# A change to a kernel

A Trainium2 kernel in raw Bass. Each change is traced through the code before it is run; then its result is given, and at the end why.

## The inputs

The reference program's inputs, by name, type and shape:

~~~text
x: float32 [4, 512, 256]
ctx_1024: float32 [4, 512, 256]
g_xattn: float32 [1]
g_ffn: float32 [1]
L0_xattn_Wq: float32 [256, 256]
L0_xattn_bq: float32 [256]
L0_xattn_Wk: float32 [256, 256]
L0_xattn_bk: float32 [256]
L0_xattn_Wv: float32 [256, 256]
L0_xattn_bv: float32 [256]
L0_xattn_Wo: float32 [256, 256]
L0_xattn_bo: float32 [256]
L0_ffn_w_router: float32 [256, 8]
L0_ffn_fc1_w: float32 [8, 256, 512]
L0_ffn_fc2_w: float32 [8, 256, 256]
L0_ffn_gate_w: float32 [256, 512]
L0_ffn_up_w: float32 [256, 512]
L0_ffn_down_w: float32 [512, 256]
~~~

## The kernel

This version passes the check below. Parts that the changes do not touch are left out, as marked.

~~~python
from contextlib import ExitStack
import concourse.bass as bass
from concourse import mybir
P = 128
ALU = mybir.AluOpType
ACT = mybir.ActivationFunctionType
AX = mybir.AxisListType
F32 = mybir.dt.float32
BF16 = mybir.dt.bfloat16
U32 = mybir.dt.uint32
I32 = mybir.dt.int32
def flamingo_layer(nc, x, ctxT, g_xattn, g_ffn, WqT, bq, WkT, bk, WvT, bv, WoT, bo,
                   w_router, fc1_w, fc2_w, gate_w, up_w, down_w, out):
    B, S, D = x.shape
    H = 16
    DK = D // H
    T = B * S
    NT = T // P
    TB = S // P
    DC = D // P
    E = fc1_w.shape[0]
# ... lines 22 to 25 left out
    G = 4
    NG = H // G
# ... lines 28 to 31 left out
    KS = TERMS * DK
    KM = KS + 2
    VW = 2 * DK
    VS = DK + 1
    VROW = (H - 1) * VS + VW
    SLOTS = (2 * T + E * (P - 1)) // P
    UN = 3
    assert SLOTS % UN == 0
    PASSES = SLOTS // UN
    EPS = 1e-5
    q_scr = nc.dram_tensor("q_parts", (B, 3, D, S), BF16, kind="Internal").ap()
    k_scr = nc.dram_tensor("k_parts", (B, 3, D, S), BF16, kind="Internal").ap()
# ... lines 44 to 46 left out
    DT = D + 2
    slot_x = nc.dram_tensor("slot_x", (ROWS, DT), F32, kind="Internal").ap()
    token_y = nc.dram_tensor("token_y", (2 * T + SLOTS * P, D), F32, kind="Internal").ap()
    with ExitStack() as stack:
        def sb(name, shape, dt=F32):
            return stack.enter_context(nc.sbuf_tensor(name, shape, dt))
        def sem(name):
            return stack.enter_context(nc.semaphore(name))
        def sems(name, n):
            return [sem(f"{name}{i}") for i in range(n)]
        ident = sb("ident", [P, P])
        before = sb("before", [P, P])
        ones = sb("ones", [P, P])
        W = {n: sb(f"w_{n}", [P, DC, D]) for n in "qkvo"}
        wr = sb("wr", [P, DC, E])
        wgate = sb("wgate", [P, DC, ISH])
        wup = sb("wup", [P, DC, ISH])
        wdown = sb("wdown", [P, IC, D])
# ... lines 65 to 71 stand in the diff
        tg = sb("tg", [P, 2])
        X = sb("X", [P, NT, D])
        CH = sb("CH", [P, NT, DT])
        ZERO = sb("ZERO", [P, DT])
# ... lines 76 to 84 left out
        PS = stack.enter_context(nc.psum_tensor("PS", [P, 8, 512], F32))
        fc1 = R3[:, :].rearrange("p (c e n) -> p c e n", c=DC, e=E)
        XN = R2[:, 0:2048].rearrange("p (s t d) -> p s t d", s=2, t=TB)
        XNT = R2[:, 2048:4096].rearrange("p (s c n) -> p s c n", s=2, c=DC)
        CT = R2[:, 4096:6144].rearrange("p (s c n) -> p s c n", s=2, c=DC)
        REST = R3[:, 0:2048].rearrange("p (j n) -> p j n", j=4)
        QP = R3[:, 5120:8192].bitcast(BF16).rearrange("p (j a n) -> p j a n", j=4, a=3)
        QS = [R1[:, 1024 * g:1024 * (g + 1)].bitcast(BF16).rearrange("p (h n) -> p h n", h=G) for g in range(NG)]
        KST = [R1[:, 4096 + 1024 * g:4096 + 1024 * (g + 1)].bitcast(BF16).rearrange("p (h n) -> p h n", h=G)
               for g in range(NG)]
        PT = R2[:, :].rearrange("p (k h n) -> p k h n", k=TB, h=G)
        VA = R4[:, 0:NT * VROW].rearrange("p (t w) -> p t w", t=NT)
        OT = [R4[:, NT * VROW + 512 * i:NT * VROW + 512 * (i + 1)] for i in range(2)]
# ... lines 98 to 100 left out
        CTT = R4[:, 0:2048].rearrange("p (s c n) -> p s c n", s=2, c=DC)
        H2T = R1[:, 0:4096].rearrange("p (c n) -> p c n", c=DC)
        SG = R2[:, 4096:5120].rearrange("p (s n) -> p s n", s=2)
        HS = R1[:, 4096:8192].rearrange("p (s c n) -> p s c n", s=2, c=IC)
        XG = R4[:, 3072:3072 + UN * DT].rearrange("p (s d) -> p s d", s=UN)
        XGT = R4[:, 768:1536].rearrange("p (s d) -> p s d", s=UN)
        HE = R4[:, 1536:2304].rearrange("p (s d) -> p s d", s=UN)
        HET = R4[:, 2304:3072].rearrange("p (s d) -> p s d", s=UN)
# ... lines 109 to 140 left out
        w_in = {n: sem(f"w_in_{n}") for n in ("q", "k", "v", "o", "router", "shared", "fc1", "fc2", "bias", "small")}
        x_in = sems("x_in", B)
        ct_in = sems("ct_in", 2)
        const_ready, consts = sem("const_ready"), sem("consts")
        scaled = sem("scaled")
        ln_stats, ln_mv, ln_ve, ln_rstd = sem("ln_stats"), sem("ln_mv"), sem("ln_ve"), sem("ln_rstd")
        xn_ready, xt_done, xnt_ready = sem("xn_ready"), sem("xt_done"), sem("xnt_ready")
        qk_done, v_done = sem("qk_done"), sem("v_done")
        wq_scaled = sem("wq_scaled")
        q1_ready, q2_ready, q3_ready = (sem(n) for n in ("q1_ready", "q2_ready", "q3_ready"))
# ... lines 151 to 156 stand in the diff
        smax_done, max_ready = sem("smax_done"), sem("max_ready")
        mt_done, m1_ready, m2_ready = sem("mt_done"), sem("m1_ready"), sem("m2_ready")
        m_in = sems("m_in", 2)
        st_done, exp_done, pv_done, ot_ready = sem("st_done"), sem("exp_done"), sem("pv_done"), sem("ot_ready")
        ot_t, rden_ready, ctx_ready = sem("ot_t"), sem("rden_ready"), sem("ctx_ready")
        ct_t, wo_done, x1_ready = (sem(n) for n in ("ct_t", "wo_done", "x1_ready"))
        ctt_ready, h2t_ready = sems("ctt_ready", DC), sems("h2t_ready", DC)
        tg_bo_ready, x_biased = sem("tg_bo_ready"), sem("x_biased")
        h2_ready, h2_t, lg_done, lg_ready = (sem(n) for n in ("h2_ready", "h2_t", "lg_done", "lg_ready"))
        dve_route, chosen, ranked, placed = sem("dve_route"), sem("chosen"), sem("ranked"), sem("placed")
        counted, table_ready, gap_ready, exp_sc = sem("counted"), sem("table_ready"), sem("gap_ready"), sem("exp_sc")
        tokens_in, token_of, dest_ready, combined = (sem(n) for n in ("tokens_in", "token_of", "dest_ready", "combined"))
        zero_ready, zero_out, padded, scattered = sem("zero_ready"), sem("zero_out"), sem("padded"), sem("scattered")
        gu_done, silu_ready, hs_ready, down_done, base_ready = (sem(n) for n in ("gu_done", "silu_ready", "hs_ready", "down_done", "base_ready"))
        xg_in = sems("xg_in", UN)
        xg_t, xgt_ready, h1_done, se_ready, he_ready, he1 = (sem(n) for n in ("xg_t", "xgt_ready", "h1_done", "se_ready", "he_ready", "he1"))
        he_t, het_ready, y_done, y_ready = (sem(n) for n in ("he_t", "het_ready", "y_done", "y_ready"))
        y_out = sems("y_out", UN)
        ga_in = sems("ga_in", B)
        tile_ready, out_done = sem("tile_ready"), sem("out_done")
# ... lines 177 to 190 left out
        EARLY_V = ((0, 0, 0, 0), (0, 0, 0, 0), (0, 0, 0, 0), (1, 1, 1, 1))
        EARLY_J = ((0, 0, 0, 0), (0, 0, 0, 0), (2, 2, 2, 2), (2, 2, 3, 3))
        def smax_schedule(i, kt):
            s = 4 * i + 6 + kt
# ... lines 195 to 213 left out
        def qk_bank(b, j):
            return 2 + j if b < B - 1 or j < 2 else j - 2
        def smax_bank(n):
            if n < 7:
                return (7, 6)[n % 2]
            if n < 12:
                return (7, 1)[n % 2]
            return (6, 4, 5)[n % 3] if n < EARLY else 3 + n % 3
# ... lines 222 to 229 stand in the diff
        def _(sp):
            sp.dma_start(CT[:, 0, :, :], ctxT[:, 0:S].rearrange("(c p) n -> p c n", p=P)).then_inc(ct_in[0], 16)
# ... lines 232 to 239 stand in the diff
                    dst = k_scr if j < 2 else q_scr
                    sp.wait_ge(q3_ready, 4 * b + j + 1)
                    sp.dma_start(dst[b, :, (j % 2) * P:(j % 2 + 1) * P, :].rearrange("a p n -> p a n"), QP[:, j, :, :])\
                      .then_inc(qp_out[j], 16)
# ... lines 244 to 246 left out
            def load_group(i):
                b, g = divmod(i, NG)
                if i >= NG:
                    sp.wait_ge(st_done, G * TB * (i - NG + 1))
                rows = slice(g * G * DK, (g + 1) * G * DK)
                for t in range(TERMS):
                    sp.dma_start(QS[g][t * DK:(t + 1) * DK, :, :],
                                 q_scr[b, Q_PART[t], rows, :].rearrange("(h d) n -> d h n", h=G)).then_inc(ld_group[g], 16)
                    sp.dma_start(KST[g][t * DK:(t + 1) * DK, :, :],
                                 k_scr[b, K_PART[t], rows, :].rearrange("(h d) n -> d h n", h=G)).then_inc(ld_group[g], 16)
            def load_max(i):
                for part, s in ((0, m1_ready), (1, m2_ready)):
                    sp.wait_ge(s, i + 1)
                    sp.dma_start(QS[i % NG][KS + part:KS + part + 1, :, :].rearrange("p h n -> p (h n)"),
# ... lines 261 to 272 left out
            for i in range(GROUPS):
# ... lines 274 to 277 left out
                if i == 1:
                    for t_, src in ((wgate, gate_w), (wup, up_w), (wdown, down_w)):
                        sp.dma_start(t_[:, :, :], src.rearrange("(c p) n -> p c n", p=P)).then_inc(w_in["shared"], 16)
                    sp.dma_start(wr[:, :, :], w_router.rearrange("(c p) n -> p c n", p=P)).then_inc(w_in["router"], 16)
                if 2 <= i < 2 + E // 2:
                    e = slice(2 * (i - 2), 2 * (i - 1))
                    for c in range(DC):
                        sp.dma_start(fc1[:, c, e, :], fc1_w[e, c * P:(c + 1) * P, :].rearrange("e p n -> p e n"))\
                          .then_inc(w_in["fc1"], 16)
                    for c in range(IE // P):
                        sp.dma_start(fc2[:, c, e, :], fc2_w[e, c * P:(c + 1) * P, :].rearrange("e p n -> p e n"))\
                          .then_inc(w_in["fc2"], 16)
# ... lines 290 to 322 left out
            for n in range(NT // 2):
# ... lines 324 to 328 left out
                sp.dma_start(out[b, 2 * h * P:2 * (h + 1) * P, :].rearrange("(t p) d -> p t d", p=P),
                             X[:, 2 * n:2 * n + 2, :]).then_inc(out_done, 16)
            sp.wait_ge(out_done, 16 * (NT // 2))
        @block.gpsimd
        def _(pool):
            nc.gpsimd.memset(ident[:, :], 0.0).then_inc(const_ready, 1)
            nc.gpsimd.memset(before[:, :], 1.0).then_inc(const_ready, 1)
            nc.gpsimd.memset(ones[:, :], 1.0).then_inc(consts, 1)
            nc.gpsimd.memset(minus_half[:, :], -0.5).then_inc(consts, 1)
            nc.gpsimd.memset(ZERO[:, 0:D], 0.0).then_inc(zero_ready, 1)
            nc.gpsimd.memset(ZERO[:, D:D + 1], 16.0 * T).then_inc(zero_ready, 1)
            nc.gpsimd.memset(ZERO[:, D + 1:DT], -1.0).then_inc(zero_ready, 1)
            nc.gpsimd.iota(spill[:, :], [[P, SLOTS]], base=2 * T, channel_multiplier=1,
                           allow_small_or_imprecise_dtypes=True).then_inc(tokens_in, 1)
            nc.gpsimd.iota(CH[:, :, D], [[2 * P, NT]], base=0, channel_multiplier=2,
# ... lines 344 to 358 left out
            nc.gpsimd.memset(VA[:, :, :], 1.0).then_inc(va_ones, 1)
            pool.wait_ge(consts, 2)
            pool.wait_ge(va_ones, 1)
            def rstd_first(b):
                pool.wait_ge(ln_ve, b + 1)
                sl = slice(b * TB, (b + 1) * TB)
                nc.gpsimd.tensor_tensor(rstd[:, sl], var_eps[:, sl], minus_half[:, sl], ALU.pow).then_inc(ln_rstd, 1)
            def third_part(b, j):
                pool.wait_ge(q2_ready, 4 * b + j + 1)
# ... lines 368 to 382 stand in the diff
                nc.gpsimd.tensor_tensor(rstd[:, sl], var_eps[:, sl], minus_half[:, sl], ALU.pow).then_inc(ln_rstd, 1)
            def scatter(b):
                pool.wait_ge(tokens_in, 2)
                pool.wait_ge(placed, b + 1)
# ... lines 387 to 390 left out
            pool.wait_ge(xn_ready, NT)
            pool.wait_ge(tg_bo_ready, 1)
            for t in range(NT):
                nc.gpsimd.tensor_tensor(X[:, t, :], X[:, t, :], tg_bo[:, :], ALU.add).then_inc(x_biased, 1)
# ... lines 395 to 402 left out
                pool.wait_ge(y_ready, j + 1)
                nc.gpsimd.indirect_dma_start(token_y, bass.IndirectOffsetOnAxis(ap=dest[:, j:j + 1], axis=0),
                                             YE[:, j % UN, :], None).then_inc(y_out[j % UN], 16)
        @block.scalar
# ... lines 407 to 418 stand in the diff
            act.wait_ge(w_in["q"], 16)
            for c in range(DC):
                nc.scalar.activation(W["q"][:, c, :], W["q"][:, c, :], ACT.Copy, scale=0.25).then_inc(wq_scaled, 1)
            def xnt_copy(b):
                if b >= 2:
                    act.wait_ge(qk_done, 4 * (b - 1))
                for c in range(DC):
                    act.wait_ge(xt_done, 2 * b + c + 1)
                    nc.scalar.copy(XNT[:, b % 2, c, :], PS[:, c, :]).then_inc(xnt_ready, 1)
            def bias_of(j):
                return bias_sc[:, 1 - j // 2, j % 2:j % 2 + 1]
            def first_part(b, j):
                act.wait_ge(qk_done, 4 * b + j + 1)
                if b:
                    act.wait_ge(qp_out[j], 16 * b)
                nc.scalar.activation(QP[:, j, 0, :], PS[:, qk_bank(b, j), :], ACT.Identity, bias=bias_of(j),
                                     scale=1.0).then_inc(q1_ready, 1)
            def second_part(b, j):
                act.wait_ge(rest_ready, 4 * b + j + 1)
                nc.scalar.copy(QP[:, j, 1, :], REST[:, j, :]).then_inc(q2_ready, 1)
            def m_first(i):
                act.wait_ge(mt_done, i + 1)
# ... lines 441 to 463 stand in the diff
                if i >= 2:
                    act.wait_ge(ot_t, i - 1)
                nc.scalar.copy(OT[i % 2], PS[:, 6, :]).then_inc(ot_ready, 1)
            def ctt_first(b):
# ... lines 468 to 470 left out
                nc.scalar.copy(ctt(b, 0), PS[:, bank("ctx_t", b, 0), :]).then_inc(ctt_ready[0], 1)
            def h2t_first(b):
                act.wait_ge(h2_t, 2 * b + 1)
                nc.scalar.copy(H2T[:, 0, b * S:(b + 1) * S], PS[:, bank("h2_t", b, 0), :]).then_inc(h2t_ready[0], 1)
            for i in range(GROUPS):
                for kt in range(TB):
                    for j in range(G):
                        act.wait_ge(st_done, G * (TB * i + kt) + j + 1)
                        if i:
                            act.wait_ge(pv_done, TB * (i - 1) + kt + 1)
                        nc.scalar.activation(PT[:, kt, j, :], PS[:, (G * (TB * i + kt) + j) % 3, :], ACT.Exp).then_inc(exp_done, 1)
                        n = TB * i + kt - TAIL
# ... lines 483 to 488 left out
                        if j == 2 and kt == 0 and i:
                            out_copy(i - 1)
                        if j == 2 and kt == 2 and i + 1 < GROUPS:
                            m_first(i + 1)
# ... lines 493 to 514 left out
            nc.scalar.copy(XGT[:, 0, :], PS[:, 0, 0:D]).then_inc(xgt_ready, 1)
            def hidden_copy(j, u):
                act.wait_ge(he_t, j + 1)
                nc.scalar.copy(HET[:, u, :], PS[:, 4, 0:IE]).then_inc(het_ready, 1)
            def slot_acts(it, u, first, last):
# ... lines 520 to 523 left out
                if not (last and u == UN - 1):
                    act.wait_ge(xg_t, j + 2)
                    nc.scalar.copy(XGT[:, (u + 1) % UN, :], PS[:, 0, 0:D]).then_inc(xgt_ready, 1)
# ... lines 527 to 534 left out
        def _(dve):
            def layernorm(b, n0):
                sl = slice(b * TB, (b + 1) * TB)
                for t in range(TB):
                    nc.vector.bn_stats(stats[:, b * TB + t, :], X[:, b * TB + t, :]).then_inc(ln_stats, 1)
                dve.wait_ge(ln_stats, 4 * (n0 + b + 1))
                for t in range(TB):
                    nc.vector.bn_aggr(mv[:, b * TB + t, :], stats[:, b * TB + t, :]).then_inc(ln_mv, 1)
                dve.wait_ge(ln_mv, 4 * (n0 + b + 1))
                nc.vector.tensor_scalar(var_eps[:, sl], mv[:, sl, 1], EPS, None, ALU.add).then_inc(ln_ve, 1)
            def normalise(b, n0, dst, ready):
                dve.wait_ge(ln_rstd, n0 + b + 1)
                for t in range(TB):
                    tt = b * TB + t
                    nc.vector.tensor_scalar(dst(t), X[:, tt, :], mv[:, tt, 0:1], rstd[:, tt:tt + 1],
                                            ALU.subtract, ALU.mult).then_inc(ready, 1)
            def one_max(n):
# ... lines 552 to 556 left out
                nc.vector.tensor_reduce(nmax[:, i % 2, j * TB + qt:j * TB + qt + 1], PS[:, smax_bank(n), :], AX.X,
                                        ALU.max, negate=True).then_inc(max_ready, 1)
            early = iter(range(EARLY))
            def early_max(count):
                for _ in range(count):
                    one_max(next(early))
            def m_second(i):
                dve.wait_ge(m1_ready, i + 1)
                nc.vector.tensor_tensor(mparts[:, i % 2, 1, :], PS[0:G * TB, 7, 0:P], mparts[:, i % 2, 0, :],
                                        ALU.subtract).then_inc(m2_ready, 1)
            def rest(b, j):
                dve.wait_ge(q1_ready, 4 * b + j + 1)
                if b:
                    dve.wait_ge(q3_ready, 4 * (b - 1) + j + 1)
# ... lines 571 to 612 stand in the diff
                    one_max(TB * s + qt)
            def denominators(i):
                dve.wait_ge(ot_t, i + 1)
                if i >= 2:
                    dve.wait_ge(ctx_ready, i - 1)
                o = PS[:, 7, :].rearrange("p (q h w) -> p q h w", q=TB, h=G)
                nc.vector.reciprocal(rden[:, i % 2, :, :], o[:, :, :, DK]).then_inc(rden_ready, 1)
            def head_out(i):
                b, g = divmod(i, NG)
                dve.wait_ge(rden_ready, i + 1)
                o = PS[:, 7, :].rearrange("p (q h w) -> p q h w", q=TB, h=G)
                nc.vector.tensor_tensor(
# ... lines 625 to 633 stand in the diff
                    dve.wait_ge(wo_done, 2 * (b - 1))
                nc.vector.tensor_copy(ctt(b, 1), PS[:, bank("ctx_t", b, 1), :]).then_inc(ctt_ready[1], 1)
            def residual(b):
                dve.wait_ge(x_biased, TB * (b + 1))
                for h in range(2):
                    dve.wait_ge(wo_done, 2 * b + h + 1)
                    tt = slice(b * TB + 2 * h, b * TB + 2 * h + 2)
                    nc.vector.scalar_tensor_tensor(out=X[:, tt, :], in0=PS[:, bank("wo", b, h), :].rearrange("p (t d) -> p t d", t=2),
                                                   scalar=tg[:, 0:1], in1=X[:, tt, :], op0=ALU.mult, op1=ALU.add)\
                        .then_inc(x1_ready, 1)
            def statistics(b):
                dve.wait_ge(x1_ready, 2 * b + 2)
                layernorm(b, B)
            def h2t_second(b):
                dve.wait_ge(h2_t, 2 * b + 2)
                dve.wait_ge(st_done, G * TB * (GROUPS - 1 + b // 2))
                nc.vector.tensor_copy(H2T[:, 1, b * S:(b + 1) * S], PS[:, bank("h2_t", b, 1), :]).then_inc(h2t_ready[1], 1)
# ... lines 651 to 654 left out
            def hidden(b, c):
# ... lines 656 to 659 left out
                nc.vector.tensor_tensor(HS[:, b % 2, c, :], SG[:, n % 2, :], PS[:, gu_bank(n, 1), :], ALU.mult)\
                    .then_inc(hs_ready, 1)
            def shared_out(b, h):
                dve.wait_ge(down_done, 2 * b + h + 1)
                tt = slice(b * TB + 2 * h, b * TB + 2 * h + 2)
                nc.vector.scalar_tensor_tensor(out=X[:, tt, :], in0=PS[:, 6 + h, :].rearrange("p (t d) -> p t d", t=2),
                                               scalar=tg[:, 1:2], in1=X[:, tt, :], op0=ALU.mult, op1=ALU.add)\
# ... lines 667 to 705 left out
            def tabulate():
# ... lines 707 to 710 left out
                nc.vector.tensor_tensor(pad[:, :], PS[0:1, bank("count", 0), 0:E], ecap[0:1, :], ALU.add).then_inc(table_ready, 1)
                step(nc.vector.tensor_reduce(tl[:, 0, :], cnt_gt[:, :, :], AX.X, ALU.add))
                src = 0
                for n, d in enumerate((1, 2, 4)):
# ... lines 715 to 717 left out
                    src = to
# ... lines 719 to 721 left out
                many([nc.vector.tensor_tensor(ge[0:1, 1, :, :], ge[0:1, 0, :, :],
                                              hop[:, :].unsqueeze(1).to_broadcast([1, SLOTS, E]), ALU.mult),
                      nc.vector.tensor_reduce(eidf[:, :], ge[:, 0, :, :], AX.X, ALU.add)])
                step(nc.vector.tensor_reduce(rowf[:, :], ge[0:1, 1, :, :], AX.X, ALU.add))
                nc.vector.scalar_tensor_tensor(out=row[:, :], in0=io40[0:1, :], scalar=float(P), in1=rowf[:, :],
                                               op0=ALU.mult, op1=ALU.add).then_inc(table_ready, 1)
# ... lines 728 to 748 left out
                    statistics(2)
            def normalised(b):
                normalise(b, B, lambda t: CH[:, b * TB + t, 0:D], h2_ready)
            dve.wait_ge(consts, 9)
# ... lines 753 to 758 stand in the diff
                        if i:
                            n = TB * kt + qt - OUT_AT
                            if n == 0:
                                denominators(i - 1)
                            elif n == 1:
                                head_out(i - 1)
                        if TB * kt + qt == M2_AT and i + 1 < GROUPS:
                            m_second(i + 1)
                    tail(TB * i + kt - TAIL)
# ... lines 768 to 807 left out
            def slot_result(it, u):
                dve.wait_ge(y_done, it * UN + u + 1)
                wait(dve, y_out[u], it * 16)
                nc.vector.tensor_copy(YE[:, u, :], PS[:, 5 + u, 0:D]).then_inc(y_ready, 1)
            def destination(j):
                u = j % UN
                dve.wait_ge(xg_in[u], 16 * (j // UN + 1))
                nc.vector.scalar_tensor_tensor(out=destf[:, j:j + 1], in0=XG[:, u, D + 1:DT], scalar=eidf[:, j:j + 1],
                                               in1=XG[:, u, D:D + 1], op0=ALU.not_equal, op1=ALU.add).then_inc(token_of, 1)
# ... lines 817 to 820 left out
            for j in range(SLOTS):
# ... lines 822 to 824 left out
                nc.vector.tensor_tensor(HE[:, u, :], SE[:, u, :], PS[:, 1 + u, IE:I2], ALU.mult).then_inc(he_ready, 1)
# ... lines 826 to 833 left out
            def combine(t):
                dve.wait_ge(ga_in[t // TB], 16)
                dve.wait_ge(base_ready, 2 * min(t // TB + 1, B - 1))
                nc.vector.scalar_tensor_tensor(out=X[:, t, :], in0=GA[:, t, 0, :], scalar=scg[:, 0, t:t + 1],
                                               in1=X[:, t, :], op0=ALU.mult, op1=ALU.add).then_inc(combined, 1)
                dve.wait_ge(combined, t + 1)
                nc.vector.scalar_tensor_tensor(out=X[:, t, :], in0=GA[:, t, 1, :], scalar=scg[:, 1, t:t + 1],
                                               in1=X[:, t, :], op0=ALU.mult, op1=ALU.add).then_inc(tile_ready, 1)
# ... lines 842 to 856 left out
        def _(pe):
            mm = nc.tensor.matmul
            pe.wait_ge(consts, 1)
            for _ in range(WARM):
                mm(PS[:, 7, 0:P], ones[:, :], ones[:, :], start=True, stop=True)
            pe.wait_ge(consts, 3)
            def rows_transpose(b):
                for c in range(DC):
# ... lines 865 to 871 stand in the diff
            def scores_for_max(n):
                s, qt = divmod(n, TB)
                i, j = divmod(s, G)
# ... lines 875 to 886 stand in the diff
                    pe.wait_ge(rest_ready, 4 * (B - 1) + 2)
                wait(pe, max_ready, max_user(n))
                mm(PS[:, smax_bank(n), :], QS[g][0:KS, j, qt * P:(qt + 1) * P], KST[g][0:KS, j, :],
# ... lines 890 to 895 stand in the diff
            early = iter(range(EARLY))
# ... lines 897 to 943 stand in the diff
                pe.wait_ge(exp_done, G * (TB * i + kt + 1))
# ... lines 945 to 951 stand in the diff
                              start=(kt == 0), stop=(kt == TB - 1), tile_position=(0, 32 * j))
                last.then_inc(pv_done, 1)
            def out_transpose(i):
                pe.wait_ge(ot_ready, i + 1)
                pe.wait_ge(m2_ready, min(i + 2, GROUPS))
                wait(pe, ctx_ready, i)
                for qt in range(TB):
                    last = nc.tensor.transpose(PS[:, 7, qt * P:(qt + 1) * P], OT[i % 2][:, qt * P:(qt + 1) * P], ident[:, :])
                last.then_inc(ot_t, 1)
            def bank_free(kind, b, part=0):
                n = USERS.index((kind, b, part))
                if n < 3:
                    pe.wait_ge(max_ready, G * TB * GROUPS)
# ... lines 965 to 976 left out
            def ctx_transpose(b):
                pe.wait_ge(ctx_ready, NG * (b + 1))
                for c in range(DC):
                    bank_free("ctx_t", b, c)
                    for t in range(TB):
                        last = nc.tensor.transpose(PS[:, bank("ctx_t", b, c), t * P:(t + 1) * P],
                                                   CH[:, b * TB + t, c * P:(c + 1) * P], ident[:, :])
                    last.then_inc(ct_t, 1)
            def out_projection(b):
                pe.wait_ge(w_in["o"], 16)
                for c in range(DC):
                    pe.wait_ge(ctt_ready[c], b + 1)
                for h in range(2):
                    bank_free("wo", b, h)
                    for t in range(2):
                        for c in range(DC):
                            last = mm(PS[:, bank("wo", b, h), t * D:(t + 1) * D],
                                      ctt(b, c)[:, (2 * h + t) * P:(2 * h + t + 1) * P],
                                      W["o"][:, c, :], start=(c == 0), stop=(c == DC - 1))
                    last.then_inc(wo_done, 1)
            def h2_transpose(b):
                pe.wait_ge(h2_ready, TB * (b + 1))
                for c in range(DC):
                    bank_free("h2_t", b, c)
                    for t in range(TB):
                        last = nc.tensor.transpose(PS[:, bank("h2_t", b, c), t * P:(t + 1) * P],
                                                   CH[:, b * TB + t, c * P:(c + 1) * P], ident[:, :])
                    last.then_inc(h2_t, 1)
            def router(b):
                pe.wait_ge(w_in["router"], 16)
                for c in range(DC):
                    pe.wait_ge(h2t_ready[c], b + 1)
                bank_free("router", b)
                for t in range(TB):
                    for c in range(DC):
                        last = mm(PS[:, bank("router", b), t * E:(t + 1) * E], H2T[:, c, b * S + t * P:b * S + (t + 1) * P], wr[:, c, :],
                                  start=(c == 0), stop=(c == DC - 1))
                last.then_inc(lg_done, 1)
            def rank(b):
                sl = slice(b * TB, (b + 1) * TB)
                at = PS[:, bank("rank", b), 0:TB * E]
                pe.wait_ge(chosen, b + 1)
# ... lines 1019 to 1024 stand in the diff
                if n == 1:
                    out_projection(0)
                if n == 2:
                    ctx_transpose(1)
# ... lines 1029 to 1037 left out
            pe.wait_ge(rest_ready, 4 * B)
            for i in range(GROUPS):
                b, g = divmod(i, NG)
                pe.wait_ge(m_in[i % 2], 32 * (i // 2 + 1))
                if i < NG:
                    pe.wait_ge(kones, g + 1)
                def scores(kt, j):
                    n = G * (TB * i + kt) + j
                    if n >= 3:
                        pe.wait_ge(exp_done, n - 2)
                    mm(PS[:, n % 3, :], KST[g][0:KM, j, kt * P:(kt + 1) * P], QS[g][0:KM, j, :],
                       start=True, stop=True).then_inc(st_done, 1)
                for kt in range(TB):
                    s = smax_schedule(i, kt)
                    mx = [lambda n=TB * s + qt: scores_for_max(n) for qt in range(TB)] if s is not None else \
                        [lambda: None] * TB
                    scores(kt, 0)
                    scores(kt, 1)
                    mx[0]()
                    scores(kt, 2)
                    mx[1]()
                    if kt:
                        values(i, kt - 1)
                    elif i:
                        values(i - 1, TB - 1)
                    if kt == 1 and i:
                        out_transpose(i - 1)
                    mx[2]()
                    if kt == 2 and i + 1 < GROUPS:
# ... lines 1067 to 1072 stand in the diff
            rank(0)
            out_transpose(GROUPS - 1)
            router(1)
            def gate_up(b, c):
                n = IC * b + c
                if n == 0:
                    pe.wait_ge(w_in["shared"], 48)
# ... lines 1080 to 1084 left out
                if c == 0:
                    for d in range(DC):
# ... lines 1087 to 1089 left out
                for k, w in enumerate((wgate, wup)):
                    for d in range(DC):
                        last = mm(PS[:, gu_bank(n, k), :], w[:, d, c * P:(c + 1) * P], H2T[:, d, b * S:(b + 1) * S],
                                  start=(d == 0), stop=(d == DC - 1))
                last.then_inc(gu_done, 1)
            def down(b):
                for c in range(IC):
# ... lines 1097 to 1099 left out
                    for t in range(TB):
                        if b and c == 0:
                            pe.wait_ge(base_ready, 2 * (b - 1) + t // 2 + 1)
                        last = mm(PS[:, 6 + t // 2, (t % 2) * D:(t % 2 + 1) * D], HS[:, b % 2, c, t * P:(t + 1) * P],
                                  wdown[:, c, :], start=(c == 0 and t % 2 == 0), stop=(c == IC - 1), skip_group_check=True)
                        if t % 2 and c == IC - 1:
                            last.then_inc(down_done, 1)
            def count():
                pe.wait_ge(placed, B)
                bank_free("count", 0)
                mm(PS[:, bank("count", 0), 0:E], ones[:, :], PRE[:, NT, :], start=True, stop=True).then_inc(counted, 1)
# ... lines 1111 to 1133 left out
            pe.wait_ge(w_in["fc1"], 16 * DC * E // 2)
            pe.wait_ge(w_in["fc2"], 16 * (IE // P) * E // 2)
# ... lines 1136 to 1140 left out
            def transpose_rows(it, u):
                pe.wait_ge(xg_in[u], (it + 1) * 16)
                wait(pe, xgt_ready, it * UN + u)
                for c in range(DC):
                    last = nc.tensor.transpose(PS[:, 0, c * P:(c + 1) * P], XG[:, u, c * P:(c + 1) * P], ident[:, :])
                last.then_inc(xg_t, 1)
            def transpose_hidden(j, u):
                pe.wait_ge(he_ready, j + 1)
                wait(pe, het_ready, j)
                for c in range(IE // P):
                    last = nc.tensor.transpose(PS[:, 4, c * P:(c + 1) * P], HE[:, u, c * P:(c + 1) * P], ident[:, :])
                last.then_inc(he_t, 1)
            def second_product(j, u):
# ... lines 1154 to 1156 left out
                for c in range(IE // P):
                    last = mm(PS[:, 5 + u, 0:D], HET[:, u, c * P:(c + 1) * P], fc2[:, c, e, :],
                              start=(c == 0), stop=(c == IE // P - 1))
                last.then_inc(y_done, 1)
# ... lines 1161 to 1204 left out
def kernel(**inputs):
# ... lines 1206 to 1209 left out
    B, S, D = a['x'].shape
# ... lines 1211 to 1229 left out
~~~

## The check

Each version is built for the chip and then run in the instruction-level simulator with its race detector on. The run must end, and the outputs must be finite and agree with the reference within bounds. A version can fail by a data race, a semaphore race, a deadlock, NaN or inf, wrong values, a read of memory that it has not written, or a refusal by the build. The simulator fills memory that was never written with NaN and refuses most reads of bytes that still belong to an earlier tile.

## Change 1, to the kernel above

~~~diff
--- before.py
+++ after.py
@@ -65,7 +65,8 @@
         fc2 = sb("fc2", [P, IE // P, E, D])
         bias_qk = sb("bias_qk", [P, 2, DC])
         bias_sc = sb("bias_sc", [P, 2, DC])
-        bv_row = sb("bv_row", [P, D])
+        bv_col = sb("bv_col", [P, DC])
+        bv_wide = sb("bv_wide", [P, DC, P])
         bo_row = sb("bo_row", [P, D])
         tg_bo = sb("tg_bo", [P, D])
         gates = sb("gates", [P, 2])
@@ -151,6 +152,7 @@
         rest_ready = sem("rest_ready")
         qp_out = sems("qp_out", 4)
         va_ready = sem("va_ready")
+        bv_ready, bvo_done, bo_scaled = sem("bv_ready"), sem("bvo_done"), sem("bo_scaled")
         va_ones = sem("va_ones")
         ld_group = sems("ld_group", NG)
         kones = sem("kones")
@@ -222,8 +224,8 @@
         def max_user(n):
             users = [m for m in range(n) if smax_bank(m) == smax_bank(n)]
             return users[-1] + 1 if users else 0
-        def v_bank(t):
-            return 0 if t // 2 else 6
+        def v_bank(b, h):
+            return ((0, 6), (6, 7), (6, 0), (6, 0))[b][h]
         def ctt(b, c):
             return CTT[:, b % 2, c, :]
         @block.sync
@@ -232,8 +234,13 @@
             sp.dma_start(W["k"][:, :, :], WkT.rearrange("(c p) n -> p c n", p=P)).then_inc(w_in["k"], 16)
             sp.dma_start(W["q"][:, :, :], WqT.rearrange("(c p) n -> p c n", p=P)).then_inc(w_in["q"], 16)
             sp.dma_start(CT[:, 1, :, :], ctxT[:, S:2 * S].rearrange("(c p) n -> p c n", p=P)).then_inc(ct_in[1], 16)
-            for b in range(2, B):
+            for b in range(1, B):
+                if b == 2:
+                    sp.wait_ge(x_in[0], 16)
                 sp.dma_start(X[:, b * TB:(b + 1) * TB, :], x[b].rearrange("(t p) d -> p t d", p=P)).then_inc(x_in[b], 16)
+            sp.dma_start(bv_col[:, :], bv.rearrange("(c p) -> p c", p=P)).then_inc(w_in["small"], 16)
+            for t_, src in ((gates[:, 0:1], g_xattn), (gates[:, 1:2], g_ffn), (bo_row[:, :], bo)):
+                sp.dma_start(t_, src.partition_broadcast(P)).then_inc(w_in["small"], 16)
             sp.dma_start(W["o"][:, :, :], WoT.rearrange("(c p) n -> p c n", p=P)).then_inc(w_in["o"], 16)
             def store_parts(b):
                 for j in range(4):
@@ -368,15 +375,22 @@
                 nc.gpsimd.tensor_tensor(QP[:, j, 2, :], REST[:, j, :], QP[:, j, 1, :], ALU.subtract).then_inc(q3_ready, 1)
             rstd_first(0)
             rstd_first(1)
+            assert NG == B
             for b in range(B):
-                if b + 2 < B:
-                    rstd_first(b + 2)
                 for j in range(4):
+                    if b + 2 < B and j == (1 if b else 2):
+                        rstd_first(b + 2)
                     third_part(b, j)
                 pool.wait_ge(q3_ready, 4 * (b + 1))
+                if b == B - 1:
+                    pool.wait_ge(scaled, 3)
+                    nc.gpsimd.tensor_scalar(tg_bo[:, :], bo_row[:, :], tg[:, 0:1], None, ALU.mult).then_inc(bo_scaled, 1)
                 nc.gpsimd.memset(KST[b][KS:KM, :, :], 1.0).then_inc(kones, 1)
+                if b == 0:
+                    pool.wait_ge(w_in["small"], 64)
+                    for c in range(DC):
+                        nc.gpsimd.tensor_scalar(bv_wide[:, c, :], ones[:, :], bv_col[:, c:c + 1], None, ALU.mult).then_inc(bv_ready, 1)
                 pool.wait_ge(kones, b + 1)
-            assert NG == B
             def rstd_second(b):
                 pool.wait_ge(ln_ve, B + b + 1)
                 sl = slice(b * TB, (b + 1) * TB)
@@ -407,12 +421,17 @@
         def _(act):
             act.dma_start(W["v"][:, :, :], WvT.rearrange("(c p) n -> p c n", p=P)).then_inc(w_in["v"], 16)
             act.dma_start(X[:, 0:TB, :], x[0].rearrange("(t p) d -> p t d", p=P)).then_inc(x_in[0], 16)
-            for t_, src in ((bv_row[:, :], bv.partition_broadcast(P)), (bias_qk[:, 0, :], bq), (bias_qk[:, 1, :], bk)):
+            for t_, src in ((bias_qk[:, 0, :], bq), (bias_qk[:, 1, :], bk)):
                 act.dma_start(t_, src).then_inc(w_in["bias"], 16)
-            act.dma_start(X[:, TB:2 * TB, :], x[1].rearrange("(t p) d -> p t d", p=P)).then_inc(x_in[1], 16)
-            for t_, src in ((gates[:, 0:1], g_xattn), (gates[:, 1:2], g_ffn), (bo_row[:, :], bo)):
-                act.dma_start(t_, src.partition_broadcast(P)).then_inc(w_in["small"], 16)
-            act.wait_ge(w_in["bias"], 48)
+            def v_copy(b, h):
+                act.wait_ge(v_done, 2 * b + h + 1)
+                at = slice(b * TB + 2 * h, b * TB + 2 * h + 2)
+                nc.scalar.copy(VA[:, at, 0:H * VS].rearrange("p t (h w) -> p t h w", w=VS)[:, :, :, 0:DK],
+                               PS[:, v_bank(b, h), :].rearrange("p (t h w) -> p t h w", t=2, w=DK)).then_inc(va_ready, 1)
+            act.wait_ge(va_ones, 1)
+            v_copy(0, 0)
+            v_copy(0, 1)
+            act.wait_ge(w_in["bias"], 32)
             nc.scalar.activation(bias_sc[:, 0, :], bias_qk[:, 0, :], ACT.Copy, scale=0.25).then_inc(scaled, 1)
             nc.scalar.activation(bias_sc[:, 1, :], bias_qk[:, 1, :], ACT.Copy).then_inc(scaled, 1)
             act.wait_ge(scaled, 2)
@@ -441,23 +460,35 @@
                 if i >= 2:
                     act.wait_ge(m_in[i % 2], 32 * (i // 2))
                 nc.scalar.copy(mparts[:, i % 2, 0, :], PS[0:G * TB, 7, 0:P]).then_inc(m1_ready, 1)
+            def load_context(b):
+                act.wait_ge(v_done, 2 * (b - 1))
+                act.dma_start(CT[:, b % 2, :, :], ctxT[:, b * S:(b + 1) * S].rearrange("(c p) n -> p c n", p=P)).then_inc(ct_in[b % 2], 16)
             for b in range(B):
-                for j in range(4):
-                    if j == 1 and b == 0:
-                        xnt_copy(0)
-                    if j == (2 if b else 3) and b + 1 < B:
-                        xnt_copy(b + 1)
-                    if b == B - 1 and j == 2:
-                        m_first(0)
-                    first_part(b, j)
-                    if j:
-                        second_part(b, j - 1)
-                    if j == 1 and b + 2 < B:
-                        act.wait_ge(v_done, 2 * (b + 1))
-                        act.dma_start(CT[:, b % 2, :, :], ctxT[:, (b + 2) * S:(b + 3) * S]
-                                      .rearrange("(c p) n -> p c n", p=P)).then_inc(ct_in[b % 2], 16)
+                if b > 1:
+                    for h in range(2):
+                        v_copy(b, h)
+                first_part(b, 0)
+                first_part(b, 1)
+                if b + 2 < B:
+                    load_context(b + 2)
+                if b == 0:
+                    xnt_copy(0)
+                    v_copy(1, 0)
+                second_part(b, 0)
+                if 0 < b < B - 1:
+                    xnt_copy(b + 1)
+                if b == B - 1:
+                    m_first(0)
+                first_part(b, 2)
+                second_part(b, 1)
+                first_part(b, 3)
+                if b == 0:
+                    xnt_copy(1)
+                second_part(b, 2)
+                if b == 0:
+                    v_copy(1, 1)
                 second_part(b, 3)
-            act.wait_ge(w_in["small"], 48)
+            act.wait_ge(w_in["small"], 64)
             nc.scalar.activation(tg[:, :], gates[:, :], ACT.Tanh).then_inc(scaled, 1)
             def out_copy(i):
                 act.wait_ge(pv_done, TB * (i + 1))
@@ -571,42 +602,38 @@
                 nc.vector.scalar_tensor_tensor(out=REST[:, j, :], in0=PS[:, qk_bank(b, j), :],
                                                scalar=bias_sc[:, 1 - j // 2, j % 2:j % 2 + 1], in1=QP[:, j, 0, :],
                                                op0=ALU.add, op1=ALU.subtract).then_inc(rest_ready, 1)
-            dve.wait_ge(x_in[0], 16)
-            layernorm(0, 0)
-            dve.wait_ge(w_in["bias"], 48)
+            def normalise_x(b):
+                if b >= 2:
+                    dve.wait_ge(xt_done, 2 * (b - 1))
+                normalise(b, 0, lambda t: XN[:, b % 2, t, :], xn_ready)
+            def statistics_x(b):
+                dve.wait_ge(x_in[b], 16)
+                layernorm(b, 0)
+            statistics_x(0)
+            normalise_x(0)
+            statistics_x(1)
             dve.wait_ge(scaled, 2)
-            dve.wait_ge(va_ones, 1)
-            for b in range(B):
-                if 0 < b < B - 1:
-                    dve.wait_ge(xt_done, 2 * b)
-                    normalise(b + 1, 0, lambda t: XN[:, (b + 1) % 2, t, :], xn_ready)
+            rest(0, 0)
+            normalise_x(1)
+            rest(0, 1)
+            statistics_x(2)
+            rest(0, 2)
+            rest(0, 3)
+            normalise_x(2)
+            rest(1, 0)
+            statistics_x(3)
+            rest(1, 1)
+            rest(1, 2)
+            rest(1, 3)
+            normalise_x(3)
+            for b in (2, 3):
                 for t in range(TB):
-                    if b and t == 0:
-                        rest(b - 1, 3)
-                    if t % 2 == 0:
-                        early_max(EARLY_V[b][t])
-                    dve.wait_ge(v_done, 2 * b + t // 2 + 1)
-                    nc.vector.tensor_tensor(
-                        VA[:, b * TB + t, 0:H * VS].rearrange("p (h w) -> p h w", w=VS)[:, :, 0:DK],
-                        PS[:, v_bank(t), (t % 2) * D:(t % 2 + 1) * D].rearrange("p (h w) -> p h w", w=DK),
-                        bv_row[:, :].rearrange("p (h w) -> p h w", w=DK), ALU.add).then_inc(va_ready, 1)
-                    if t % 2:
-                        early_max(EARLY_V[b][t])
-                if b == 0:
-                    normalise(0, 0, lambda t: XN[:, 0, t, :], xn_ready)
-                    dve.wait_ge(x_in[1], 16)
-                    layernorm(1, 0)
-                    normalise(1, 0, lambda t: XN[:, 1, t, :], xn_ready)
-                if b + 2 < B:
-                    dve.wait_ge(x_in[b + 2], 16)
-                    layernorm(b + 2, 0)
-                for j in range(3):
+                    early_max(EARLY_V[b][t])
+                for j in range(4):
                     early_max(EARLY_J[b][j])
                     if b == B - 1 and j == 2:
                         m_second(0)
                     rest(b, j)
-                early_max(EARLY_J[b][3])
-            rest(B - 1, 3)
             early_max(EARLY - sum(map(sum, EARLY_V + EARLY_J)))
             def head_max(s):
                 for qt in range(TB):
@@ -625,9 +652,11 @@
                     CH[:, b * TB:(b + 1) * TB, g * G * DK:(g + 1) * G * DK].rearrange("p q (h w) -> p q h w", h=G),
                     o[:, :, :, 0:DK], rden[:, i % 2, :, :].unsqueeze(3).to_broadcast([P, TB, G, DK]),
                     ALU.mult).then_inc(ctx_ready, 1)
-            dve.wait_ge(w_in["small"], 48)
-            dve.wait_ge(scaled, 3)
-            nc.vector.tensor_scalar(tg_bo[:, :], bo_row[:, :], tg[:, 0:1], None, ALU.mult).then_inc(tg_bo_ready, 1)
+            def bias_row():
+                dve.wait_ge(bo_scaled, 1)
+                dve.wait_ge(bvo_done, 1)
+                nc.vector.scalar_tensor_tensor(out=tg_bo[:, :], in0=PS[:, 7, 0:D], scalar=tg[:, 0:1], in1=tg_bo[:, :],
+                                               op0=ALU.mult, op1=ALU.add).then_inc(tg_bo_ready, 1)
             def ctt_second(b):
                 dve.wait_ge(ct_t, 2 * b + 2)
                 if b >= 2:
@@ -753,6 +782,8 @@
             for i in range(GROUPS):
                 for kt in range(TB):
                     s = smax_schedule(i, kt)
+                    if i == 0 and kt == 1:
+                        bias_row()
                     for qt in range(TB):
                         if s is not None:
                             one_max(TB * s + qt)
@@ -865,7 +896,7 @@
                     pe.wait_ge(xn_ready, TB * (b + 1))
                     if b:
                         pe.wait_ge(xnt_ready, 2 * b)
-                    pe.wait_ge(va_ready, TB * max(b, 1))
+                    pe.wait_ge(va_ready, 2 * b if b == B - 1 else 1)
                     for t in range(TB):
                         last = nc.tensor.transpose(PS[:, c, t * P:(t + 1) * P], XN[:, b % 2, t, c * P:(c + 1) * P], ident[:, :])
                     last.then_inc(xt_done, 1)
@@ -875,12 +906,14 @@
                 b, g = divmod(i, NG)
                 if j == 0 and qt == 0:
                     pe.wait_ge(ld_group[g], 16 * 2 * TERMS * (b + 1))
+                if n == 0:
+                    pe.wait_ge(va_ready, 4)
                 if n == 1:
-                    pe.wait_ge(va_ready, 2 * TB + 2)
+                    pe.wait_ge(va_ready, 5)
                 if n == 7:
                     pe.wait_ge(xnt_ready, 2 * B)
                 if n == 12:
-                    pe.wait_ge(va_ready, 3 * TB + 2)
+                    pe.wait_ge(va_ready, 7)
                 if n in (13, 14):
                     pe.wait_ge(rest_ready, 4 * (B - 2) + n - 10)
                 if n == EARLY:
@@ -890,6 +923,8 @@
                    start=True, stop=True).then_inc(smax_done, 1)
             def max_transpose(i):
                 pe.wait_ge(max_ready, TB * G * (i + 1))
+                if i == 1:
+                    pe.wait_ge(tg_bo_ready, 1)
                 if i >= 2:
                     pe.wait_ge(ctx_ready, i - 1)
                 nc.tensor.transpose(PS[0:G * TB, 7, 0:P], nmax[:, i % 2, :], ident[:, :]).then_inc(mt_done, 1)
@@ -897,47 +932,63 @@
             def early_scores(count):
                 for _ in range(count):
                     scores_for_max(next(early))
-            for b in range(B):
-                s = b % 2
+            def value_rows(b, h):
                 pe.wait_ge(w_in["v"], 16)
-                pe.wait_ge(ct_in[s], 16 * (b // 2 + 1))
-                if b == B - 1:
+                pe.wait_ge(ct_in[b % 2], 16 * (b // 2 + 1))
+                if (b, h) in ((1, 0), (2, 0), (3, 0)):
+                    pe.wait_ge(va_ready, (2, 3, 5)[b - 1])
+                if b >= 2 and h == 1:
+                    pe.wait_ge(xnt_ready, 2 * b + 1)
+                if b == B - 1 and h == 0:
                     pe.wait_ge(max_ready, 6)
-                for t in range(TB):
-                    if b:
-                        pe.wait_ge(va_ready, TB * (b - 1) + 2 * (t // 2) + 2)
-                        pe.wait_ge(xnt_ready, 2 * (b + 1))
+                for t in (2 * h, 2 * h + 1):
                     for c in range(DC):
-                        last = mm(PS[:, v_bank(t), (t % 2) * D:(t % 2 + 1) * D], CT[:, s, c, t * P:(t + 1) * P],
+                        last = mm(PS[:, v_bank(b, h), (t % 2) * D:(t % 2 + 1) * D], CT[:, b % 2, c, t * P:(t + 1) * P],
                                   W["v"][:, c, :], start=(c == 0), stop=(c == DC - 1))
                     if t % 2:
                         last.then_inc(v_done, 1)
                     early_scores(EARLY_V[b][t])
-                for j in range(4):
-                    if j == 1 and b == 0:
-                        rows_transpose(0)
-                    if j == (2 if b else 3) and b + 1 < B:
-                        rows_transpose(b + 1)
-                    if j == 2:
-                        pe.wait_ge(xnt_ready, 2 * (b + 1))
-                    if b:
-                        pe.wait_ge(rest_ready, 4 * (b - 1) + j + 1)
-                    if b == B - 1 and j == 2:
-                        pe.wait_ge(va_ready, TB * B)
-                    if b == B - 1 and j == 3:
-                        pe.wait_ge(max_ready, 12)
-                    if j < 2:
-                        pe.wait_ge(w_in["k"], 16)
-                    else:
-                        pe.wait_ge(wq_scaled, DC)
-                    w, src = (W["k"], CT) if j < 2 else (W["q"], XNT)
-                    for c in range(DC):
-                        last = mm(PS[:, qk_bank(b, j), :], w[:, c, (j % 2) * P:(j % 2 + 1) * P], src[:, s, c, :],
-                                  start=(c == 0), stop=(c == DC - 1))
-                    last.then_inc(qk_done, 1)
-                    if b == B - 1 and j == 2:
-                        max_transpose(0)
-                    early_scores(EARLY_J[b][j])
+            def chunk(b, j):
+                if j == 2:
+                    pe.wait_ge(xnt_ready, 2 * (b + 1))
+                if b:
+                    pe.wait_ge(rest_ready, 4 * (b - 1) + j + 1)
+                if b == B - 1 and j == 2:
+                    pe.wait_ge(va_ready, 2 * B)
+                if b == B - 1 and j == 3:
+                    pe.wait_ge(max_ready, 12)
+                if j < 2:
+                    pe.wait_ge(w_in["k"], 16)
+                else:
+                    pe.wait_ge(wq_scaled, DC)
+                w, src = (W["k"], CT) if j < 2 else (W["q"], XNT)
+                for c in range(DC):
+                    last = mm(PS[:, qk_bank(b, j), :], w[:, c, (j % 2) * P:(j % 2 + 1) * P], src[:, b % 2, c, :],
+                              start=(c == 0), stop=(c == DC - 1))
+                last.then_inc(qk_done, 1)
+                if b == B - 1 and j == 2:
+                    max_transpose(0)
+                early_scores(EARLY_J[b][j])
+            value_rows(0, 0)
+            value_rows(0, 1)
+            chunk(0, 0)
+            chunk(0, 1)
+            rows_transpose(0)
+            value_rows(1, 0)
+            chunk(0, 2)
+            chunk(0, 3)
+            rows_transpose(1)
+            value_rows(1, 1)
+            for b in range(1, B):
+                if b > 1:
+                    value_rows(b, 0)
+                    value_rows(b, 1)
+                chunk(b, 0)
+                chunk(b, 1)
+                if b + 1 < B:
+                    rows_transpose(b + 1)
+                chunk(b, 2)
+                chunk(b, 3)
             early_scores(2)
             def values(i, kt):
                 b, g = divmod(i, NG)
@@ -945,7 +996,7 @@
                 if kt == 0 and i:
                     pe.wait_ge(ot_ready, i)
                 if kt == 0 and i == 0:
-                    pe.wait_ge(va_ready, TB * B)
+                    pe.wait_ge(va_ready, 2 * B)
                     pe.wait_ge(max_ready, EARLY)
                 for j in range(G):
                     last = mm(PS[32 * j:32 * j + VW, 6, :], VA[:, b * TB + kt, (g * G + j) * VS:(g * G + j) * VS + VW], PT[:, kt, j, :],
@@ -1019,6 +1070,13 @@
                 bank_free("rank", b)
                 mm(at, before[:, :], OHS[:, sl, :].rearrange("p t e -> p (t e)"), start=True, stop=False)
                 mm(at, ones[:, :], PRE[:, sl, :].rearrange("p t e -> p (t e)"), start=False, stop=True).then_inc(ranked, 1)
+            def bias_product():
+                pe.wait_ge(bv_ready, DC)
+                pe.wait_ge(w_in["o"], 16)
+                pe.wait_ge(m2_ready, 1)
+                for c in range(DC):
+                    last = mm(PS[:, 7, 0:D], bv_wide[:, c, :], W["o"][:, c, :], start=(c == 0), stop=(c == DC - 1))
+                last.then_inc(bvo_done, 1)
             def tail(n):
                 if n == 0:
                     ctx_transpose(0)
@@ -1067,6 +1125,8 @@
                         max_transpose(i + 1)
                     scores(kt, 3)
                     mx[3]()
+                    if i == 0 and kt == 0:
+                        bias_product()
                     tail(TB * i + kt - TAIL)
             values(GROUPS - 1, TB - 1)
             h2_transpose(1)
~~~

### Trace

1. Hunks in order.
 - `bv_row` becomes `bv_col` and `bv_wide`.
 - New semaphores are `bv_ready`, `bvo_done`, `bo_scaled`.
 - `v_bank(b, h)` now gives (0,6), (6,7), (6,0), (6,0).
 - SP takes x[1], `bv_col`, the gates and `bo_row`.
 - Pool moves `rstd_first(2)` and `(3)` inside the j loop, and builds `bv_wide` and the first `tg_bo`.
 - ACT drains V through `v_copy` (`va_ready` now ends at 8), and its loop is reordered.
 - DVE's prologue is unrolled without V; `bias_row` replaces the old `tg_bo` line.
 - PE: the prologue becomes `value_rows`/`chunk`, with new `va_ready` thresholds; `bias_product` uses bank 7, and `max_transpose(1)` waits on `tg_bo_ready`.

2. Sizes and DMA counts. `bv_row` was 256 fp32 per partition, 1024 B; `bv_wide` is 2·128·4 = 1024 B, and `bv_col` adds 8 B. Growth is negligible. `small` now receives four DMAs, 64, and both waits say 64. `bias` receives two, 32, and ACT waits for 32. `bv.rearrange("(c p) -> p c", p=P)` has a strided last dim; the Trainium skill's DMA page says this lowers to one descriptor per element, 256 here, which is slow but far below its limit. Whether the builder objects to such a pattern is not printed.

3. `va_ready` order. ACT issues `v_copy` as (0,0), (0,1), (1,0), (1,1), (2,0), (2,1), (3,0), (3,1), so counts 1 to 8. PE's `v_done` follows the same order. `values` waits for `2 * B` = 8, the full count.

4. Bank 0. V(0,0) writes it; `rows_transpose(0)` waits `va_ready` 1. `rows_transpose(1)` and `(2)` wait `xnt_ready` 2 and 4. V(2,1) waits `xnt_ready` 5, which is batch 2's c=0 copy. `rows_transpose(3)` waits `va_ready` 6 = v_copy(2,1). V(3,1) waits `xnt_ready` 7. `chunk(3,2)` uses `qk_bank` 0 and waits 8. Each user waits for the previous reader.

5. Banks 6 and 7. Bank 6: V(0,1), V(1,0) after `va_ready` 2, V(2,0) after 3, score n=1 after 5, V(3,0) after `max_ready` 6 (n=5 is the last early user), n=12 after 7. Bank 7: warm matmuls, V(1,1) on the same engine, n=0 after `va_ready` 4. Does V(1,1) lack a wait it needs? Only PE's own warm writes precede it, and matmuls complete in program order.

6. Bank 1 and the chunk banks. Score n=7 waits `xnt_ready` 8; `chunk(3,3)` waits `max_ready` 12, past n=11. Banks 2 to 5 are held by `rest_ready, 4 * (b - 1) + j + 1`, and `rest` itself waits on `q1_ready`, so both readers are done. n=13 and n=14 wait 11 and 12, the batch-2 readers of banks 4 and 5.

7. Could the first batch deadlock? PE runs V(0,*), `chunk(0,0)`, `chunk(0,1)`, then `rows_transpose(0)` on `xn_ready` 4, which DVE gives before `rest(0,0)`. ACT does first_part(0,0) and (0,1), `load_context(2)` (`v_done` 2), `xnt_copy(0)`, v_copy(1,0) (`v_done` 3, and PE's V(1,0) precedes `chunk(0,2)`), then `second_part(0,0)` on `rest_ready` 1. DVE reaches that after `statistics_x(1)`, fed by SP's x[1]. `rows_transpose(1)` needs `xn_ready` 8: `normalise_x(1)` follows `rest(0,0)` and `rstd_first(1)` stands before Pool's loop. Every wait points backwards.

8. Pool's `rstd_first(2)` precedes third_part(0,2) and waits `ln_ve` 3, from `statistics_x(2)`, after `rest(0,1)` only. `rstd_first(3)` follows third_part(1,0) and waits `ln_ve` 4, given after `rest(1,0)`. `normalise_x(2)` sits after `rest(0,3)`, whose q1 needs no third part. For b=2,3 nothing is called. The cycle feared here is absent.

9. Middle trip, b=2. ACT's v_copy(2,0) needs V(2,0), which needs context 2, loaded in b=0. PE: V(2,1), `chunk(2,0)` with n=0,1, `chunk(2,1)` with n=2,3, `rows_transpose(3)` on `xn_ready` 16. DVE's `normalise_x(3)` stands before any early max and needs `xt_done` 4. DVE then takes two maxima before each `rest(2,j)`, the same 2,2,2,2 that PE issues after each chunk.

10. Last trip, b=3. V(3,0) waits `max_ready` 6, met before `rest(2,2)`. Scores 8 to 11 ride V; 12,13 and 14,15 ride chunks 0 and 1. `max_transpose(0)` needs 16 maxima: DVE takes 14 and 15 after `rest(3,0)`, whose q1 comes before ACT blocks in `m_first(0)`. DVE's 16 to 18 follow `max_transpose(0)` on PE and need no ACT work beyond the earlier rests; `m_second(0)` then finds `m1_ready`. It runs through. Left-out SP lines order the group loads.

11. Is CT overwritten too early by `load_context`? For b=2 ACT has passed `qk_done` 2 (both K chunks) and `v_done` 2; for b=3, `qk_done` 6 and `v_done` 4. These cover all CT readers of the slot. XN slot reuse is held by `xt_done` 2 and 4, XNT by `qk_done` 4 and 8.

12. The V copy's shapes: output [P,2,16,16] with head step 17, input 512 columns as 2·16·16. These agree. The ones column at DK is untouched, and `va_ones` is now waited on by ACT, the new writer.

13. Bias folding. Removing bv from V shifts each normalised context by bv, since the weights sum to one; the loss is bv·Wo. `bias_product` with `bv_wide[:, c, :]` (each row's value repeated over 128 columns) gives that row on every partition, K chunks matching `W["o"]`. `tg_bo` = bo·tg, then PS·tg + `tg_bo`. The sum is the old bias term.

14. Bank 7 around it. `bias_product` follows `m2_ready` 1, so ACT's and DVE's reads of the first transpose are over; `max_ready` 16 had already passed, including n=10. DVE reads after `bvo_done`; the next writer, `max_transpose(1)` at kt=2, waits `tg_bo_ready` 1. DVE's `bias_row` at kt=1 has PE's product from kt=0, issued after `mx[3]()`. `bo_scaled` needs Pool to pass `scaled` 3, and ACT's tanh stands before the Exp loop. No wait returns to later DVE work.

15. Operands. `bias_row` has one PSUM tensor input and one SBUF. Pool reads SBUF only. `ones` is covered by Pool's `consts` 2, `bv_col` and `bo_row` by `small` 64, `tg` on DVE by the chain through `bo_scaled`. Pool's add to X still waits `tg_bo_ready`.

16. Weighing: no fault was found on printed lines. The riskiest new access is `bias_product` into bank 7, closed by `pe.wait_ge(tg_bo_ready, 1)` and `pe.wait_ge(m2_ready, 1)`. Residual risk lies in the strided `bv_col` load and left-out SP lines. The forecast is a pass.

Verdict before the run: it passes the check (chance of passing: 87 in 100).

### Result

The version was refused by the build.

~~~text
ValueError: Your last dimension for in_bv_dram ap.ap=[[1, 128], [128, 2]] isn't contiguous! This results in O(n) DMAs for 1 element each. Fix or silence with `dma_start(..., allow_slow_non_contiguous=True)` or `with nc.allow_non_contiguous_dma(reason=...)`, which add [1, 1] padding
  line 1287, in kernel: flamingo_layer(nc, *args)
  line 231, in flamingo_layer: @block.sync
  line 241, in _: sp.dma_start(bv_col[:, :], bv.rearrange("(c p) -> p c", p=P)).then_inc(w_in["small"], 16)
~~~

## Trying a fix

Step 2 saw the strided last dim of `bv_col` but left the builder's answer open. The message's source `[[1, 128], [128, 2]]` is `bv.rearrange("(c p) -> p c", p=P)`: 128 partitions at step 1, then DC = 2 elements 128 apart, so every element needs its own descriptor. The new SP load set it off. Reading `(p c)` instead would be contiguous but would pair `bv` with the wrong rows of `W["o"]`. Without the allowance that the message names, a repair here must load contiguously and still put element c·128+p on partition p. The old `partition_broadcast` row is contiguous; multiplying it by `ident` and summing along the free dimension yields that column on chip. Loading into `bv_wide` itself adds no memory. DVE can do this before its group loop without waiting for PE; Pool's early expansion must go.

~~~diff
--- before.py
+++ after.py
@@ -239,5 +239,5 @@
                     sp.wait_ge(x_in[0], 16)
                 sp.dma_start(X[:, b * TB:(b + 1) * TB, :], x[b].rearrange("(t p) d -> p t d", p=P)).then_inc(x_in[b], 16)
-            sp.dma_start(bv_col[:, :], bv.rearrange("(c p) -> p c", p=P)).then_inc(w_in["small"], 16)
+            sp.dma_start(bv_wide[:, :, :].rearrange("p c n -> p (c n)"), bv.partition_broadcast(P)).then_inc(w_in["small"], 16)
             for t_, src in ((gates[:, 0:1], g_xattn), (gates[:, 1:2], g_ffn), (bo_row[:, :], bo)):
                 sp.dma_start(t_, src.partition_broadcast(P)).then_inc(w_in["small"], 16)
@@ -384,11 +384,8 @@
                 pool.wait_ge(q3_ready, 4 * (b + 1))
                 if b == B - 1:
+                    pool.wait_ge(w_in["small"], 64)
                     pool.wait_ge(scaled, 3)
                     nc.gpsimd.tensor_scalar(tg_bo[:, :], bo_row[:, :], tg[:, 0:1], None, ALU.mult).then_inc(bo_scaled, 1)
                 nc.gpsimd.memset(KST[b][KS:KM, :, :], 1.0).then_inc(kones, 1)
-                if b == 0:
-                    pool.wait_ge(w_in["small"], 64)
-                    for c in range(DC):
-                        nc.gpsimd.tensor_scalar(bv_wide[:, c, :], ones[:, :], bv_col[:, c:c + 1], None, ALU.mult).then_inc(bv_ready, 1)
                 pool.wait_ge(kones, b + 1)
             def rstd_second(b):
@@ -653,4 +650,13 @@
                     o[:, :, :, 0:DK], rden[:, i % 2, :, :].unsqueeze(3).to_broadcast([P, TB, G, DK]),
                     ALU.mult).then_inc(ctx_ready, 1)
+            dve.wait_ge(consts, 3)
+            dve.wait_ge(w_in["small"], 64)
+            nc.vector.tensor_tensor(bv_wide[:, :, :], bv_wide[:, :, :], ident[:, :].unsqueeze(1).to_broadcast([P, DC, P]),
+                                    ALU.mult).then_inc(bv_ready, 1)
+            dve.wait_ge(bv_ready, 1)
+            nc.vector.tensor_reduce(bv_col[:, :], bv_wide[:, :, :], AX.X, ALU.add).then_inc(bv_ready, 1)
+            dve.wait_ge(bv_ready, 2)
+            for c in range(DC):
+                nc.vector.tensor_scalar(bv_wide[:, c, :], ones[:, :], bv_col[:, c:c + 1], None, ALU.mult).then_inc(bv_ready, 1)
             def bias_row():
                 dve.wait_ge(bo_scaled, 1)
@@ -1072,5 +1078,5 @@
                 mm(at, ones[:, :], PRE[:, sl, :].rearrange("p t e -> p (t e)"), start=False, stop=True).then_inc(ranked, 1)
             def bias_product():
-                pe.wait_ge(bv_ready, DC)
+                pe.wait_ge(bv_ready, DC + 2)
                 pe.wait_ge(w_in["o"], 16)
                 pe.wait_ge(m2_ready, 1)
~~~

Every source row is now contiguous, and `small` still ends at 64. On DVE `bv_ready` counts product 1, sum 2, expansions 3 and 4; PE waits for `DC + 2` = 4. Each DVE step waits for the one before it, and PE already takes `ident` after `consts` 3. DVE waits here only for Pool's constants and DMAs, so no cycle is added. The remaining risk is a fault the build refusal hid in the reordered prologue. Chance of passing: 80 in 100.

The patched version failed with a data race.

~~~text
RaceCondition: Serialization hazard (Pool instruction with Q7 core 6 writing SBUF partitions 96-111 then Pool instruction with Q7 core 0 writing SBUF partitions 96-111): the earlier instruction is Pool instruction #46 and engine Pool is only synchronized with Pool instructions through #45 when the current instruction issues; two Q7 cores both reading, or both writing, the same 16 SBUF partitions at the same time can corrupt data and hang the Pool engine (seen on trn2 hardware). Make the Pool engine wait for the earlier instruction's completion before it issues the current one.
Earlier instruction:
[cut]
~~~

### A second try, on top of the first

The refused load is gone and the run reaches the simulator; another fault of the change, hidden until now, shows. The message names two Pool instructions writing partitions 96-111, first by core 6, then by core 0; the instruction print is cut. Core 6 writes 96-111 when the operand starts at partition 0; core 0 does when it starts at 96. The latter is likely `KST[b][KS:KM, :, :]`, with KS likely 96. Before the change `pool.wait_ge(q3_ready, 4 * (b + 1))` covered the last Pool instruction ahead of that memset. At b = B-1 the change puts the `tg_bo` product between them, with no wait on its completion: likely #46. The memset must wait for `bo_scaled` 1. The removed `bv_wide` lines had the mirrored slip behind the memset; later Pool work waits for `kones`.

~~~diff
--- before.py
+++ after.py
@@ -387,4 +387,5 @@
                     pool.wait_ge(scaled, 3)
                     nc.gpsimd.tensor_scalar(tg_bo[:, :], bo_row[:, :], tg[:, 0:1], None, ALU.mult).then_inc(bo_scaled, 1)
+                    pool.wait_ge(bo_scaled, 1)
                 nc.gpsimd.memset(KST[b][KS:KM, :, :], 1.0).then_inc(kones, 1)
                 pool.wait_ge(kones, b + 1)
~~~

At b = B-1 the memset now issues only after the `tg_bo` product has completed, so core 0 can no longer meet core 6 on partitions 96-111. For the other b the old `q3_ready` wait still stands directly ahead of it. The new wait is fed by Pool's own preceding instruction, so it adds no cycle, and `bo_scaled` still ends at 1. What remains is the unrun rest of the kernel, including the DVE column work. Chance of passing: 82 in 100.

The patched version passed the check.

The pass confirms the contiguous load and the wait between the `tg_bo` product and the memset; the patched version was not run on a chip. It cures both faults. The column work moves from Pool to DVE, and the last memset waits for `tg_bo`. KS = 96 and #46 were guesses at left-out lines. "Each DVE step waits for the one before it" is false: the second expansion follows the first without a wait.

## Why change 1 failed

The load's rule is the builder's: in raw Bass, `dma_start` refuses a source whose last dimension is strided, as here, unless told otherwise. The Trainium skill's DMA page gives the cost behind it and advises rearranging. Before the change `bv.partition_broadcast(P)` kept the row contiguous.

The second rule is that consecutive Pool instructions are no barrier between the Q7 cores, which the Trainium skill's GPSIMD page states. The cores of a compute instruction are counted from its operand's start partition, so two starts can put different cores on the same 16 partitions, even in different tensors. The hazard is real on trn2, and a wait for the earlier instruction's completion closes it. Before the change no Pool instruction stood between the `q3_ready` wait and the memset, and the `kones` wait came directly behind it.

On a chip. The build refuses this version, so no program exists and nothing reaches a chip.

The trace in hindsight. Step 2 stopped short. It found the pattern, called it "slow but far below its limit", and left the builder's answer open, although a refusal by the build is among the listed ways to fail; step 16 kept it as residual risk and wrongly forecast a pass, at 87. The printed evidence was the line itself: `(c p) -> p c` makes the last step P = 128, while neighbouring loads such as `WkT.rearrange("(c p) n -> p c n", p=P)` keep a contiguous `n` last.

Step 15 asked which memory Pool reads and whether its inputs are ready, but not which cores its neighbouring instructions use. The first try's run showed what that missed. The hunk showed the order: the `q3_ready` wait, the new `tg_bo` product from partition 0, then the memset from partition KS, with no wait between the last two. The change's `bv_wide` lines stood behind the memset in the same way, ahead of the `kones` wait; the first try removed them, so no run tested that pair.

To carry over. In raw Bass, when a change replaces a broadcast load by a transposing view of a vector, work out the step of the last dimension of the DMA's pattern; if it is larger than 1, expect the builder to refuse it unless the explicit allowance is given, in the call or by a `with` block around it. When it puts a Pool compute instruction before or after one whose start partition puts other cores on the same 16 partitions, look for a wait on completion between the two.
